# Transformer layer: LoRA-adapted multi-head attention, then a top-2 mixture of experts

A Trainium2 kernel in raw Bass, and a series of changes to it. Each change is traced through the code, then its result is given.

The kernel runs 16 batches of attention followed by 16 batches of expert layers, with one instruction stream per engine and semaphores as the only order between them. In attention iteration `i` the tensor engine issues, in 16 steps of 4 tiles, the scores of batch `i + 1` and the transposed scores of batch `i`. The vector engine takes row maxima from the first; the scalar engine takes exponentials of the second, which `weigh` multiplies with the values in `V32`. PSUM bank 7, `small`, serves projections and transposes one after another: `fill` awaits the `small_emptied` count of all earlier names in `small_uses`, and each emptying call awaits its `small_filled` count, `negmax_rest` by way of the `negmax_hi` count that `negate_max` raises after it. Score banks and transposed-score banks are rings of three, released through `max_taken` and `probs_ready`; the last batch uses the five banks of `LAST_BANKS` for its transposed scores.

## The inputs

The reference program's inputs, by name, type and shape:

~~~text
L0_attn_x: float32 [16, 512, 128]
L0_attn_Wq: float32 [128, 128]
L0_attn_bq: float32 [128]
L0_attn_Aq: float32 [8, 128]
L0_attn_Bq: float32 [128, 8]
L0_attn_Wk: float32 [128, 128]
L0_attn_bk: float32 [128]
L0_attn_Ak: float32 [8, 128]
L0_attn_Bk: float32 [128, 8]
L0_attn_Wv: float32 [128, 128]
L0_attn_bv: float32 [128]
L0_attn_Av: float32 [8, 128]
L0_attn_Bv: float32 [128, 8]
L0_attn_Wo: float32 [128, 128]
L0_attn_bo: float32 [128]
L0_attn_Ao: float32 [8, 128]
L0_attn_Bo: float32 [128, 8]
L0_attn_rezero: float32 [1]
L0_ffn_gate_w: float32 [128, 8]
L0_ffn_gate_b: float32 [8]
L0_ffn_w1: float32 [8, 128, 256]
L0_ffn_b1: float32 [8, 256]
L0_ffn_w2: float32 [8, 256, 128]
L0_ffn_b2: float32 [8, 128]
~~~

## The kernel

This version passes the check below. Parts that the changes do not touch are left out, as marked.

~~~python
from contextlib import ExitStack
import concourse.bass as bass
from concourse import mybir
F32 = mybir.dt.float32
F32R = mybir.dt.float32r
I32 = mybir.dt.int32
ALU = mybir.AluOpType
ACT = mybir.ActivationFunctionType
AX_X = mybir.AxisListType.X
P = 128
B = 16
S = 512
C = 128
H = 16
D = C // H
R = 8
E = 8
F = 256
TOP = 2
QT = S // P
G = 4
J = H // G
STEPS = G * QT
TILES = STEPS * J
FC = F // P
EPS = 1e-5
LORA_SCALE = 1.0 / R
QK_SCALE = float(1.0 / (D ** 0.5))
RSQRT_SEED = float(0x5F3759DF)
TURN = 2
PRING = 2
SRING = 3
GH = G // 2
PART_ROWS = J * D
POS_ROW = 3 * PART_ROWS
MAX_ROW = POS_ROW + 2 * J
ALL_ROWS = MAX_ROW + 2 * J
STACK_DMAS = 3 + 3 * J
MAX_DMAS = 16 * 2
NEWTON = 3
CTX_STEPS = (6, 7, 8, 11)
def hold(eng, sem, value, held):
    need(eng, sem, value)
    eng.sem_inc(held, 1)
class Trip:
    def __init__(self, eng, reg):
        self.eng, self.reg, self.gained = eng, reg, {}
    def since(self, sem, per_trip):
        key = (sem.name, per_trip)
        if key not in self.gained:
            self.gained[key] = self.eng.snap(self.reg * per_trip)
        return self.gained[key]
def need(eng, sem, value):
    if isinstance(value, tuple):
        trip, per_trip, plus = value
        assert plus > 0
        with eng.register() as target:
            eng.reg_add(target, trip.since(sem, per_trip), plus)
            eng.wait_ge(sem, target)
    elif value > 0:
        eng.wait_ge(sem, value)
def count(it, per, plus, turn=TURN):
    trip, c = it
    return per * c + plus if trip is None else (trip, turn * per, per * c + plus)
def later(it, n):
    return (it[0], it[1] + n)
def small_uses(i):
    if i == -1:
        return ["xn0", "q0", "k0", "v0", "xn1", "q1", "k1", "maxA"]
    if i == B:
        return ["ctx0", "ctx1", "ctx2", "ctx3", "attn", "out"]
    names = ["maxB"]
    if i + 1 < B:
        names += ["v"]
    if i + 2 < B:
        names += ["xn", "q", "k"]
    if i >= 1:
        names += ["ctx0", "ctx1", "ctx2"]
    if i + 1 < B:
        names += ["maxA"]
    if i >= 1:
        names += ["ctx3", "attn", "out"]
    return names
def small_count(it, name):
    trip, c = it
    n = sum(len(small_uses(i)) for i in range(-1, c)) + small_uses(c).index(name)
    return n if trip is None else (trip, TURN * len(small_uses(TURN)), n)
def then(value, n):
    return value[:2] + (value[2] + n,) if isinstance(value, tuple) else value + n
def chain(eng, step):
    eng.sem_clear(step)
    n = [0]
    def link(ins):
        n[0] += 1
        ins.then_inc(step, 1)
        eng.wait_ge(step, n[0])
    return link
def attention(nc, ctx, d, X1, shared):
    def sb(name, shape, dt=F32):
        return ctx.enter_context(nc.sbuf_tensor(name, shape, dt))
    def sem(name):
        return ctx.enter_context(nc.semaphore(name))
    ident = shared["ident"]
    WT = sb("WT", [P, 4, C])
    LA = shared["LA"]
    LB = sb("LB", [R, 4, C])
    qk_bias = sb("qk_bias", [P, 2])
    bv_all = sb("bv_all", [P, C])
    bo_all = sb("bo_all", [P, C])
    rezero = sb("rezero", [P, 1])
# ... lines 111 to 129 left out
    inv = sb("inv", [P, QT, H])
    attn = sb("attn", [P, QT, C])
    attnT = sb("attnT", [P, S])
    k_aug = [probs[32 * h:32 * h + ALL_ROWS - POS_ROW, :, :, :] for h in range(2)]
    q_aug = probs[64:64 + MAX_ROW - POS_ROW, 0, :, :]
    PS = shared["PS"]
    def ring(b, k):
        return (TILES * (b[1] % TURN) + k) % SRING
    def freed(b, k):
        at = ring(b, k)
        if k >= SRING:
            return count(b, TILES, k - SRING + 1)
        before = (None, b[1] + 1)
        last = max(n for n in range(TILES) if ring(before, n) == at)
        return count(b, TILES, last + 1 - TILES)
    sc_bank = lambda b, k: PS[:, ring(b, k), :]
    LAST_BANKS = (0, 1, 3, 4, 5)
    def st_bank(b, k):
        if b == (None, B - 1):
            return PS[:, LAST_BANKS[k % len(LAST_BANKS)], :]
        return PS[:, SRING + ring(b, k), :]
    def st_freed(b, k):
        if b != (None, B - 1):
            return freed(b, k)
        n = len(LAST_BANKS)
        return TILES * (B - 1) + (k - n + 1 if k >= n else 0 if k >= 2 else -SRING)
    ctx_bank = PS[:, 6, :]
    small = PS[:, 7, :]
# ... lines 158 to 177 left out
    negmax_hi = sem("negmax_hi")
    negmax_placed = [sem("negmaxA_placed"), sem("negmaxB_placed")]
    scores_ready = sem("scores_ready")
    max_taken = sem("max_taken")
    st_ready = sem("st_ready")
    probs_ready = sem("probs_ready")
# ... lines 184 to 186 left out
    def rows_of(it):
        trip, c = it
        if trip is None:
            return X1[:, QT * c:QT * (c + 1), :]
        return X1[:, bass.ds(trip.reg * (TURN * QT) + QT * c, QT), :]
    def xn_turned(it):
        trip, c = it
        if trip is None and c < 2:
            return then(small_count((None, -1), f"xn{c}"), 1)
        return then(small_count(later(it, -2), "xn"), 1)
    def projected(it, name):
        trip, c = it
        if trip is None and c < 2:
            return then(small_count((None, -1), f"{name}{c}"), 1)
        return then(small_count(later(it, -2), name), 1)
# ... lines 202 to 205 left out
    def schedule(eng, iteration):
        iteration((None, 0), 0)
        with eng.Fori(0, TRIPS, 1) as reg:
            trip = Trip(eng, reg)
            for c in range(1, 1 + TURN):
                iteration((trip, c), c)
        for i in range(1 + TURN * TRIPS, B):
            iteration((None, i), i)
    consts_ready = shared["ident_ready"]
    TRIPS = (B - 4) // TURN
    def head_of(k):
        return (k + 2) % J
    def attention_sync(sp):
        def load_x(it):
            need(sp, xn_ready, count(it, 1, 0))
            trip, c = it
            src = d["x"][c] if trip is None else d["x"][bass.ds(trip.reg * TURN + c, 1), :, :].rearrange("o t c -> (o t) c")
            sp.dma_start(x_in[:, :, :], src.rearrange("(q p) c -> p q c", p=P)).then_inc(x_loaded, 16)
        def stack(it, half):
            m = it[1] % TURN
            if it[1] >= TURN:
                hold(sp, qk_split, count(it, 2, 2), sp_held)
            else:
                sp.wait_ge(qk_split, 2 * it[1] + 1)
            if it[1] >= TURN:
                need(sp, st_ready, count(later(it, -TURN), TILES, TILES // 2 * (half + 1)))
            groups = slice(GH * half, GH * half + GH)
            rows = GH * PART_ROWS * half
            for n, part in enumerate((qk_hi[0], qk_hi[0], qk_lo[0])):
                r = PART_ROWS * n
                sp.dma_start(Qst[m][r:r + PART_ROWS, groups, :].bitcast(F32),
                             part[rows:rows + GH * PART_ROWS, :].bitcast(F32)).then_inc(stacked[half], 16)
            if it[1] < TURN:
                sp.wait_ge(qk_split, 2 * it[1] + 2)
            for n, part in enumerate((qk_hi[1], qk_lo[1], qk_hi[1])):
                for j in range(J):
                    r = PART_ROWS * n + D * j
                    src = rows + GH * D * j
                    sp.dma_start(Kst[m][r:r + D, j, groups, :].bitcast(F32),
                                 part[src:src + GH * D, :].bitcast(F32)).then_inc(stacked[half], 16)
        def place_negmax(it, half):
            m = it[1] % TURN
            turned = (later(it, -1), "maxA") if half == 0 else (it, "maxB")
            need(sp, small_emptied, then(small_count(*turned), 1))
            for n, part in enumerate((nm_hi[half], nm_lo[half])):
                r = MAX_ROW + J * n
                sp.dma_start(Qst[m][r:r + J, GH * half:GH * half + GH, :].bitcast(F32), part[:, :].bitcast(F32))\
                  .then_inc(negmax_placed[half], 16)
        load_x((None, 0))
        sp.dma_start(WT[:, :, :], d["WT"].rearrange("n i o -> i n o")).then_inc(weights_in, 16)
        sp.dma_start(LA[:, :, :], d["A"].rearrange("n r i -> r n i")).then_inc(weights_in, 16)
        sp.dma_start(LB[:, :, :], d["BT"].rearrange("n r o -> r n o")).then_inc(weights_in, 16)
        sp.dma_start(qk_bias[:, :], d["qk_bias"]).then_inc(weights_in, 16)
        sp.dma_start(bv_all[:, :], d["bv"].broadcast_to([P, C])).then_inc(weights_in, 16)
        sp.dma_start(bo_all[:, :], d["bo"].broadcast_to([P, C])).then_inc(weights_in, 16)
        sp.dma_start(rezero[:, :], d["rezero"].broadcast_to([P, 1])).then_inc(weights_in, 16)
        sp.dma_start(q_aug, d["q_aug"]).then_inc(consts_in, 16)
        for h in range(2):
            sp.dma_start(k_aug[h], d["k_aug"][:, 2 * h:2 * h + 2]).then_inc(consts_in, 16)
        sp.wait_ge(consts_in, 16 * 3)
        for m in range(TURN):
            sp.dma_start(Qst[m][POS_ROW:MAX_ROW, :, :].bitcast(F32), q_aug).then_inc(aug_placed, 16)
            for h in range(2):
                sp.dma_start(Kst[m][POS_ROW:ALL_ROWS, 2 * h:2 * h + 2, :, :].bitcast(F32), k_aug[h])\
                  .then_inc(aug_placed, 16)
        load_x((None, 1))
        for m in range(TURN):
            sp.wait_ge(k_clear[m], 1)
            stack((None, m), 0)
            if m == 0:
                load_x((None, 2))
            stack((None, m), 1)
        place_negmax((None, 0), 0)
        def iteration(it, i):
            if 1 <= i < B - 1:
                stack(later(it, 1), 1)
            if i == B - 1:
                sp.wait_ge(probs_used, STEPS * (B - 1))
                sp.dma_start(w1, d["w1"].rearrange("e c h -> c e h")).then_inc(experts_in, 16)
            place_negmax(it, 1)
            if i + 3 < B:
                load_x(later(it, 3))
            if i + 2 < B:
                stack(later(it, 2), 0)
            if i + 1 < B:
                place_negmax(later(it, 1), 0)
        schedule(sp, iteration)
    def attention_gpsimd(pool):
        pool.memset(Kst[0][0:POS_ROW, :, :, :].bitcast(F32), 0.0).then_inc(k_clear[0], 1)
        def layer_norm(it):
            link = chain(pool, pool_step)
            hold(pool, stats_ready, count(it, 1, 1), pool_held)
            var, y, a, b = (nr[:, n, :] for n in range(4))
            link(pool.tensor_scalar(var, mv[:, :, 1], EPS, None, ALU.add))
            link(pool.tensor_scalar(y.bitcast(I32), var.bitcast(I32), -0.5, RSQRT_SEED, ALU.mult, ALU.add))
            for _ in range(NEWTON):
                link(pool.tensor_tensor(a, y, y, ALU.mult))
                link(pool.tensor_tensor(b, a, var, ALU.mult))
                link(pool.tensor_scalar(a, b, -0.5, 1.5, ALU.mult, ALU.add))
                link(pool.tensor_tensor(y, y, a, ALU.mult))
            link(pool.tensor_scalar(b, mv[:, :, 0], -1.0, None, ALU.mult))
# ... lines 307 to 311 left out
            need(pool, normalised, count(it, 1, 1))
            if it[0] is None and it[1] == 0:
                pool.wait_ge(bias_ready, 1)
            X = rows_of(it)
# ... lines 316 to 318 left out
        def split(it):
            m = it[1] % TURN
            for t in range(2):
                hold(pool, small_emptied, projected(it, "qk"[t]), pool_held)
                if t == 0 and it[1] >= 1:
                    for half in range(2):
                        hold(pool, stacked[half], count(it, 16 * STACK_DMAS, 0), pool_held)
# ... lines 326 to 339 left out
        def iteration(it, i):
            if i + 2 < B:
                split(later(it, 2))
            if i + 3 < B:
                layer_norm(later(it, 3))
        schedule(pool, iteration)
        pool.wait_ge(experts_in, 16 * 3)
        pool.wait_ge(st_ready, TILES * (B - 1))
        pool.tensor_copy(shared["w1_hi"], w1).then_inc(w1_split, 1)
        pool.wait_ge(w1_split, 1)
# ... lines 350 to 353 left out
    def attention_tensor(pe, prepare):
        def fill(it, name, first=False):
            need(pe, small_emptied, small_count(it, name))
        def filled(ins):
            ins.then_inc(small_filled, 1)
        def turn_xn(it, b, name):
            need(pe, normalised, count(b, 1, 1))
            fill(it, name)
            for q in range(QT):
                last = pe.transpose(small[:, q * P:(q + 1) * P], xn[:, q, :], ident[:, :])
            filled(last)
        def project_qk(it, name, n):
            fill(it, name)
            filled(pe.matmul(small, WT[:, n, :], xnT[:, :], start=True, stop=True))
        def project_v(it, name):
            fill(it, name)
            for q in range(QT):
                last = pe.matmul(small[:, q * P:(q + 1) * P], xnT[:, q * P:(q + 1) * P], WT[:, 2, :],
                                 start=True, stop=True)
            filled(last)
        def turn_max(it, b, half, name):
            need(pe, max_taken, count(b, TILES, TILES // 2 * (half + 1)))
            fill(it, name)
            filled(pe.transpose(small[0:2 * J * QT, 0:P], rowmax[:, half, :, :].rearrange("p n q -> p (n q)"),
                                ident[:, :]))
        def turn_ctx(it, b, q, name):
            need(pe, ctx_copied, count(b, G, G))
            fill(it, name)
            m = b[1] % TURN
            for g in range(G):
                last = pe.transpose(small[:, g * P:(g + 1) * P], ctxT[m][:, g, q * P:(q + 1) * P], ident[:, :])
            filled(last)
        def turn_attn(it):
            fill(it, "attn")
            for q in range(QT):
                last = pe.transpose(small[:, q * P:(q + 1) * P], attn[:, q, :], ident[:, :])
            filled(last)
        def project_o(it):
            fill(it, "out")
            for q in range(QT):
                last = pe.matmul(small[:, q * P:(q + 1) * P], attnT[:, q * P:(q + 1) * P], WT[:, 3, :],
                                 start=True, stop=True)
            filled(last)
        def score(b, k):
            s, j = k // J, k % J
            g, q = s // QT, s % QT
            m = b[1] % TURN
            need(pe, max_taken, freed(b, k))
            pe.matmul(sc_bank(b, k), Qst[m][0:MAX_ROW, g, q * P:(q + 1) * P], Kst[m][0:MAX_ROW, j, g, :],
                      start=True, stop=True).then_inc(scores_ready, 1)
        def score_t(b, k):
            s, j = k // J, head_of(k)
            g, q = s // QT, s % QT
            m = b[1] % TURN
            need(pe, probs_ready, st_freed(b, k))
            pe.matmul(st_bank(b, k), Kst[m][0:ALL_ROWS, j, g, q * P:(q + 1) * P], Qst[m][0:ALL_ROWS, g, :],
                      start=True, stop=True).then_inc(st_ready, 1)
        def weigh(b, s):
            g, q = s // QT, s % QT
            m = b[1] % TURN
            need(pe, probs_ready, count(b, TILES, J * (s + 1)))
            if q == 0:
                need(pe, ctx_copied, count(b, G, g))
            for j in range(J):
                last = pe.matmul(ctx_bank[32 * j:32 * j + 32, :], V32[m][:, q, G * g + j, :],
                                 probs[:, s % PRING, j, :], start=(q == 0), stop=(q == QT - 1))
            last.then_inc(probs_used, 1)
        pe.wait_ge(weights_in, 16 * 7)
        for n in range(4):
            last = pe.matmul(small[:, n * C:(n + 1) * C], LA[:, n, :], LB[:, n, :], start=True, stop=True)
        last.then_inc(lora_done, 1)
        pe.wait_ge(consts_ready, 16)
        pe.wait_ge(weights_ready, 3)
        first = (None, -1)
        for b in range(2):
            turn_xn(first, (None, b), f"xn{b}")
            project_qk(first, f"q{b}", 0)
            project_qk(first, f"k{b}", 1)
            if b == 0:
                project_v(first, "v0")
        pe.wait_ge(aug_placed, 16 * 3 * TURN)
        b0 = (None, 0)
        for k in range(TILES):
            if k % (TILES // 2) == 0:
                pe.wait_ge(stacked[k // (TILES // 2)], 16 * STACK_DMAS)
            score(b0, k)
            if k == TILES // 2 + 4:
                turn_max(first, b0, 0, "maxA")
        def iteration(it, i):
            ahead = i + 1 < B
            b1, b2 = later(it, 1), later(it, 2)
            for s in range(STEPS):
                if ahead and s % (STEPS // 2) == 0:
                    need(pe, stacked[s // (STEPS // 2)], count(b1, 16 * STACK_DMAS, 16 * STACK_DMAS))
                if s == 0:
                    turn_max(it, it, 1, "maxB")
                    need(pe, negmax_placed[0], count(it, MAX_DMAS, MAX_DMAS))
                if s == 8:
                    need(pe, negmax_placed[1], count(it, MAX_DMAS, MAX_DMAS))
                if s == 2 and ahead:
                    project_v(it, "v")
                if i + 2 < B:
                    if s == 3:
                        turn_xn(it, b2, "xn")
                    if s == 4:
                        project_qk(it, "q", 0)
                    if s == 5:
                        project_qk(it, "k", 1)
                if i >= 1:
                    if s in CTX_STEPS:
                        q = CTX_STEPS.index(s)
                        turn_ctx(it, later(it, -1), q, f"ctx{q}")
                    if s == 12:
                        turn_attn(it)
                    if s == 13:
                        project_o(it)
                if s == 9 and ahead:
                    turn_max(it, b1, 0, "maxA")
                for j in range(J):
                    if ahead:
                        score(b1, J * s + j)
                    score_t(it, J * s + j)
                if s >= 1:
                    weigh(it, s - 1)
                elif i >= 1:
                    weigh(later(it, -1), STEPS - 1)
                if not ahead:
                    prepare(s)
        schedule(pe, iteration)
        last = (None, B - 1)
        weigh(last, STEPS - 1)
        end = (None, B)
        def tail(e):
            if e < QT:
                turn_ctx(end, last, e, f"ctx{e}")
            if e == QT:
                turn_attn(end)
            if e == QT + 1:
                project_o(end)
        return tail
    def attention_scalar(act, prepare):
        act.dma_start(ident[:, :], d["ident"]).then_inc(consts_ready, 16)
        def exp_tile(b, k):
            s, j = k // J, head_of(k)
            need(act, st_ready, count(b, TILES, k + 1))
            if k % J == 0:
                need(act, probs_used, count(b, STEPS, s - PRING + 1))
            act.activation(probs[:, s % PRING, j, :], st_bank(b, k), ACT.Exp).then_inc(probs_ready, 1)
        def copy_ctx(b, g):
            need(act, probs_used, count(b, STEPS, QT * (g + 1)))
            act.activation(ctxT[b[1] % TURN][:, g, :], ctx_bank, ACT.Copy).then_inc(ctx_copied, 1)
        def copy_small(it, name, out):
            need(act, small_filled, then(small_count(it, name), 1))
            act.activation(out, small, ACT.Copy).then_inc(small_emptied, 1)
        def copy_qk(it, b, name, t):
            need(act, small_filled, then(small_count(it, name), 1))
            need(act, qk_split, count(b, 2, t - 1))
            act.activation(qk_full[t][:, :], small, ACT.Identity, bias=qk_bias[:, t:t + 1],
                           scale=QK_SCALE if t == 0 else 1.0).then_inc(small_emptied, 1)
        def negate_max(it, b, half, name):
            need(act, small_filled, then(small_count(it, name), 1))
            need(act, negmax_placed[half], count(b, MAX_DMAS, 0))
            act.activation(nm_hi[half][:, :], small[0:2 * J * QT, 0:P], ACT.Copy, scale=-1.0).then_inc(negmax_hi, 1)
        act.wait_ge(consts_ready, 16)
        act.activation(zeros[:, :], ident[:, 0:1], ACT.Exp)
        act.wait_ge(weights_ready, 3)
        first = (None, -1)
        for b in range(2):
            copy_small(first, f"xn{b}", xnT[:, :])
            copy_qk(first, (None, b), f"q{b}", 0)
            copy_qk(first, (None, b), f"k{b}", 1)
        act.dma_start(shared["w2"][:, :, :, :], d["w2"].rearrange("e (k p) c -> p e k c", p=P)).then_inc(experts_in, 16)
        act.dma_start(shared["b1"][:, :], d["b1T"]).then_inc(experts_in, 16)
        negate_max(first, (None, 0), 0, "maxA")
        act.wait_ge(aug_placed, 16 * 3 * TURN)
        def iteration(it, i):
            b1, b2 = later(it, 1), later(it, 2)
            for s in range(STEPS):
                for j in range(J):
                    if j == 1:
                        if s >= 1 and s % QT == 1 and s > 1:
                            copy_ctx(it, s // QT - 1)
                        if s == 1 and i >= 1:
                            copy_ctx(later(it, -1), G - 1)
                    if j == 2:
                        if s == 0:
                            negate_max(it, it, 1, "maxB")
                        if i + 2 < B:
                            if s == 3:
                                copy_small(it, "xn", xnT[:, :])
                            if s == 4:
                                copy_qk(it, b2, "q", 0)
                            if s == 5:
                                copy_qk(it, b2, "k", 1)
                        if s == 9 and i + 1 < B:
                            negate_max(it, b1, 0, "maxA")
                        if s == 12 and i >= 1:
                            copy_small(it, "attn", attnT[:, :])
                    exp_tile(it, J * s + j)
                if i == B - 1:
                    prepare(s)
        schedule(act, iteration)
        copy_ctx((None, B - 1), G - 1)
        def tail(e):
            if e == QT:
                copy_small((None, B), "attn", attnT[:, :])
        return tail
    def attention_vector(dve, prepare):
        def statistics(it):
            dve.sem_clear(stats_step)
            need(dve, x_loaded, count(it, 16, 16))
            need(dve, xn_ready, count(it, 1, 0))
            for q in range(QT):
                last = dve.bn_stats(stats[:, q, :], x_in[:, q, :])
            last.then_inc(stats_step, 1)
            dve.wait_ge(stats_step, 1)
            for q in range(QT):
                last = dve.bn_aggr(mv[:, q, :], stats[:, q:q + 1, :])
            last.then_inc(stats_ready, 1)
        def take_max(b, k):
            s, j = k // J, k % J
            g, q = s // QT, s % QT
            need(dve, scores_ready, count(b, TILES, k + 1))
            col = 2 * j + g % 2
            dve.reduce_max(rowmax[:, g // 2, col, q:q + 1], sc_bank(b, k), AX_X).then_inc(max_taken, 1)
        def place_v(it, b, name):
            need(dve, small_filled, then(small_count(it, name), 1))
            m = b[1] % TURN
            need(dve, probs_used, count(b, STEPS, -STEPS))
            dve.tensor_tensor(V32[m][:, :, :, 0:D], small.rearrange("p (q h d) -> p q h d", q=QT, d=D),
                              bv_all[:, :].rearrange("p (h d) -> p h d", d=D).unsqueeze(1)
                              .to_broadcast([P, QT, H, D]), ALU.add).then_inc(small_emptied, 1)
        def negmax_rest(it, b, half, name):
            need(dve, negmax_hi, count(b, 2, half + 1))
            dve.scalar_tensor_tensor(out=nm_lo[half][:, :], in0=small[0:2 * J * QT, 0:P], scalar=-1.0,
                                     in1=nm_hi[half][:, :].bitcast(F32), op0=ALU.mult, op1=ALU.subtract)\
               .then_inc(small_emptied, 1)
        def scale_ctx(it, b, q, name):
            dve.sem_clear(inv_ready)
            need(dve, small_filled, then(small_count(it, name), 1))
            heads = small.rearrange("p (h r) -> p h r", r=32)
            dve.reciprocal(inv[:, q, :], heads[:, :, D]).then_inc(inv_ready, 1)
            dve.wait_ge(inv_ready, 1)
            dve.tensor_tensor(attn[:, q, :].rearrange("p (h d) -> p h d", d=D), heads[:, :, 0:D],
                              inv[:, q, :].unsqueeze(2).to_broadcast([P, H, D]), ALU.mult)\
               .then_inc(small_emptied, 1)
        def add_out(it, b):
            need(dve, small_filled, then(small_count(it, "out"), 1))
            X = rows_of(b)
            dve.tensor_tensor(X, small.rearrange("p (q c) -> p q c", q=QT), X, ALU.add).then_inc(small_emptied, 1)
        first = (None, -1)
        statistics((None, 0))
        dve.wait_ge(weights_in, 16 * 7)
        dve.wait_ge(lora_done, 1)
        dve.scalar_tensor_tensor(out=WT[:, :, :], in0=small.rearrange("p (n c) -> p n c", n=4), scalar=LORA_SCALE,
                                 in1=WT[:, :, :], op0=ALU.mult, op1=ALU.add).then_inc(weights_ready, 1)
        dve.tensor_scalar(bo_all[:, :], bo_all[:, :], rezero[:, 0:1], None, ALU.mult).then_inc(bias_ready, 1)
        dve.wait_ge(weights_ready, 1)
        dve.tensor_scalar(WT[:, 3, :], WT[:, 3, :], rezero[:, 0:1], None, ALU.mult).then_inc(weights_ready, 1)
        dve.tensor_scalar(qk_bias[:, 0:1], qk_bias[:, 0:1], QK_SCALE, None, ALU.mult).then_inc(weights_ready, 1)
        dve.memset(Kst[1][0:POS_ROW, :, :, :].bitcast(F32), 0.0).then_inc(k_clear[1], 1)
        for t in range(2):
            need(dve, small_emptied, then(small_count(first, f"{'qk'[t]}0"), 1))
            dve.tensor_copy(qk_hi[t][:, :], qk_full[t][:, :]).then_inc(first_hi, 1)
            dve.wait_ge(first_hi, t + 1)
            dve.tensor_tensor(qk_lo[t][:, :], qk_full[t][:, :], qk_hi[t][:, :].bitcast(F32), ALU.subtract)\
               .then_inc(qk_split, 1)
            if t == 0:
                statistics((None, 1))
        dve.wait_ge(v_clear, 2 * TURN)
        place_v(first, (None, 0), "v0")
        for k in range(TILES):
            if k == TILES // 4:
                statistics((None, 2))
            take_max((None, 0), k)
            if k == TILES // 2 + 6:
                negmax_rest(first, (None, 0), 0, "maxA")
        def iteration(it, i):
            b1 = later(it, 1)
            for s in range(STEPS):
                for j in range(J):
                    if j == 2:
                        if s == 1:
                            negmax_rest(it, it, 1, "maxB")
                        if s == 2 and i + 1 < B:
                            place_v(it, later(it, 1), "v")
                        if i >= 1:
                            if s in CTX_STEPS:
                                q = CTX_STEPS.index(s)
                                scale_ctx(it, later(it, -1), q, f"ctx{q}")
                            if s == 13:
                                add_out(it, later(it, -1))
                        if s == 10 and i + 1 < B:
                            negmax_rest(it, b1, 0, "maxA")
                        if s == 4 and i + 3 < B:
                            statistics(later(it, 3))
                    if i + 1 < B:
                        take_max(b1, J * s + j)
                if i == B - 1:
                    prepare(s)
        schedule(dve, iteration)
        end, last = (None, B), (None, B - 1)
        def tail(e):
            if e < QT:
                scale_ctx(end, last, e, f"ctx{e}")
            if e == QT + 2:
                add_out(end, last)
        return tail
    return attention_sync, attention_gpsimd, attention_tensor, attention_scalar, attention_vector
def experts(nc, ctx, d, X1, shared, out):
    def sb(name, shape, dt=F32):
        return ctx.enter_context(nc.sbuf_tensor(name, shape, dt))
    def sem(name):
        return ctx.enter_context(nc.semaphore(name))
    ident, PS, w1_hi, w1_lo, w2, b1 = (shared[n] for n in ("ident", "PS", "w1_hi", "w1_lo", "w2", "b1"))
    HRING, HTRING, YRING = 4, PRING * J // FC, 2
    gate_w = sb("gate_w", [P, E])
    gate_b = sb("gate_b", [P, E])
    b2 = sb("b2", [E, C])
    stats = sb("f_stats", [P, QT, 6])
    mv = sb("f_mv", [P, QT, 2])
    nr = sb("f_nr", [P, 4, QT])
    xn, xT, x_hi, x_lo = (shared[n] for n in ("xn", "xnT", "qk_hi", "qk_lo"))
# ... lines 677 to 709 left out
    SMALL = ("xn", "logits", "weight", "bias")
    BIAS_AFTER = 3
    HID = E * FC
    def at(it, per, plus):
        return count(it, per, plus, turn=2)
    def rows_of(it):
        trip, c = it
        if trip is None:
            return X1[:, QT * c:QT * (c + 1), :]
        return X1[:, bass.ds(trip.reg * (2 * QT) + QT * c, QT), :]
    def small_at(it, name):
        return at(it, len(SMALL), SMALL.index(name))
    def schedule(eng, batch):
        for i in range(2):
            batch((None, i), i)
        with eng.Fori(0, B // 2 - 2, 1) as reg:
            trip = Trip(eng, reg)
            for c in range(2, 4):
                batch((trip, c), c)
        for i in range(B - 2, B):
            batch((None, i), i)
    def experts_sync(sp):
        sp.dma_start(gate_w[:, :], d["gate_w"]).then_inc(gate_in, 16)
        sp.dma_start(gate_b[:, :], d["gate_b"].broadcast_to([P, E])).then_inc(gate_in, 16)
        sp.dma_start(b2[:, :], d["b2"]).then_inc(gate_in, 16)
        def batch(it, i):
            need(sp, y_added, at(it, E, E))
            trip, c = it
            dst = out[c] if trip is None else out[bass.ds(trip.reg * 2 + c, 1), :, :].rearrange("o t c -> (o t) c")
            sp.dma_start(dst.rearrange("(q p) c -> p q c", p=P), acc[c % 2][:, :, :]).then_inc(stored[c % 2], 16)
        schedule(sp, batch)
        for m in range(2):
            sp.wait_ge(stored[m], 16 * B // 2)
# ... lines 743 to 768 left out
        def prepare(it):
            layer_norm(it)
            split(it)
        prepare((None, 0))
        def batch(it, i):
            if i + 1 < B:
                prepare(later(it, 1))
        schedule(pool, batch)
    def experts_scalar(act):
        def copy_xT(it):
            need(act, small_filled, then(small_at(it, "xn"), 1))
            need(act, x_lo_ready, at(it, 1, 0))
            act.activation(xT[:, :], small, ACT.Copy).then_inc(small_emptied, 1)
        def exp_logits(it):
            need(act, logits_ready, at(it, 1, 1))
            act.activation(gates[:, 0, :, :], logits[:, :, :], ACT.Exp).then_inc(exps_ready, 1)
        def copy_weightT(it):
            need(act, small_filled, then(small_at(it, "weight"), 1))
            act.activation(weightT[:, :], small[0:E, :], ACT.Copy).then_inc(small_emptied, 1)
# ... lines 788 to 795 left out
        def prepare(s):
            if s == 12:
                copy_xT((None, 0))
            if s == 15:
                exp_logits((None, 0))
# ... lines 801 to 813 left out
        def run(tail):
            tail_of.append(tail)
            act.wait_ge(shared["experts_in"], 16 * 3)
            schedule(act, batch)
        tail_of = []
        return prepare, run
    def experts_vector(dve):
        def statistics(it):
            dve.sem_clear(stats_step)
            X = rows_of(it)
            need(dve, xn_ready, at(it, 1, 0))
            for q in range(QT):
                last = dve.bn_stats(stats[:, q, :], X[:, q, :])
            last.then_inc(stats_step, 1)
            dve.wait_ge(stats_step, 1)
            for q in range(QT):
                last = dve.bn_aggr(mv[:, q, :], stats[:, q:q + 1, :])
            last.then_inc(stats_ready, 1)
        def wide(x):
            return x.unsqueeze(2).to_broadcast([P, QT, E])
# ... lines 834 to 843 left out
        def gate_probs(it):
            link = chain(dve, gate_step)
            need(dve, exps_ready, at(it, 1, 1))
            link(dve.reduce_sum(tiny[:, 1, :], gates[:, 0, :, :], AX_X))
            link(dve.reciprocal(tiny[:, 2, :], tiny[:, 1, :]))
            link(dve.tensor_tensor(gates[:, 1, :, :], gates[:, 0, :, :], wide(tiny[:, 2, :]), ALU.mult))
# ... lines 850 to 861 left out
            dve.scalar_tensor_tensor(out=weight[it[1] % 2][:, :, :], in0=rank[:, :, :], scalar=float(TOP) - 0.5,
                                     in1=p, op0=ALU.is_lt, op1=ALU.mult).then_inc(weight_ready, 1)
        def add_bias(it):
            m = it[1] % 2
            need(dve, small_filled, then(small_at(it, "bias"), 1))
            need(dve, y_added, at(it, E, BIAS_AFTER))
            dve.tensor_tensor(acc[m][:, :, :], small.rearrange("p (q c) -> p q c", q=QT), acc[m][:, :, :], ALU.add)\
               .then_inc(small_emptied, 1)
        def add_expert(it, e):
            m = it[1] % 2
            need(dve, y_ready, at(it, E, e + 1))
            if e == 0:
                need(dve, weight_ready, at(it, 1, 1))
                need(dve, stored[m], (it[0], 16, 16 * (it[1] // 2)) if it[0] else 16 * (it[1] // 2))
            elif e == BIAS_AFTER:
                need(dve, small_emptied, then(small_at(it, "bias"), 1))
            else:
                need(dve, y_added, at(it, E, e))
            before = acc[m] if e else rows_of(it)
            for q in range(QT):
                last = dve.scalar_tensor_tensor(out=acc[m][:, q, :], in0=y_bank(e)[:, q * C:(q + 1) * C],
                                                scalar=weight[m][:, q, e:e + 1], in1=before[:, q, :],
                                                op0=ALU.mult, op1=ALU.add)
            last.then_inc(y_added, 1)
        first = (None, 0)
        def prepare(s):
            if s == 4:
                statistics(first)
            if s == 14:
                dve.memset(beats[:, :, :, :], 0.0).then_inc(beats_clear, 1)
                dve.wait_ge(beats_clear, 1)
                dve.wait_ge(gate_in, 48)
                statistics(later(first, 1))
                gate_logits(first)
                gate_probs(first)
                gate_rank(first)
        def batch(it, i):
            nxt = later(it, 1)
            for e in range(E):
                if i == 0:
                    tail_of[0](e)
                if e >= 1:
                    add_expert(it, e - 1)
                elif i >= 1:
                    add_expert(later(it, -1), E - 1)
                if e == BIAS_AFTER:
                    add_bias(it)
                if i + 1 < B:
                    if e == 5 and i + 2 < B:
                        statistics(later(it, 2))
                    if e == 6:
                        gate_logits(nxt)
                    if e == 7:
                        gate_probs(nxt)
                        gate_rank(nxt)
        def run(tail):
            tail_of.append(tail)
            schedule(dve, batch)
            add_expert((None, B - 1), E - 1)
        tail_of = []
        return prepare, run
    def experts_tensor(pe):
        def filled(ins):
            ins.then_inc(small_filled, 1)
        def turn_xn(it):
            need(pe, xn_ready, at(it, 1, 1))
            need(pe, small_emptied, small_at(it, "xn"))
            for q in range(QT):
                last = pe.transpose(small[:, q * P:(q + 1) * P], xn[:, q, :], ident[:, :])
            filled(last)
        def gate(it):
            need(pe, small_emptied, small_at(it, "logits"))
            for q in range(QT):
                last = pe.matmul(small[:, q * E:(q + 1) * E], xT[:, q * P:(q + 1) * P], gate_w[:, :],
                                 start=True, stop=True)
            filled(last)
        def turn_weight(it):
            need(pe, weight_ready, at(it, 1, 1))
            need(pe, small_emptied, small_at(it, "weight"))
            for q in range(QT):
                last = pe.transpose(small[0:E, q * P:(q + 1) * P], weight[it[1] % 2][:, q, :], ident[:, :])
            filled(last)
        def bias(it):
            need(pe, small_emptied, small_at(it, "bias"))
            for q in range(QT):
                last = pe.matmul(small[:, q * P:(q + 1) * P], weightT[:, q * P:(q + 1) * P], b2[:, :],
                                 start=True, stop=True)
            filled(last)
# ... lines 950 to 968 left out
        def prepare(s):
            if s == 11:
                turn_xn(first)
            if s == 13:
                pe.wait_ge(gate_in, 48)
                gate(first)
        def batch(it, i):
            nxt = later(it, 1)
            need(pe, x_lo_ready, at(it, 1, 1))
            for e in range(E):
# ... lines 979 to 985 left out
                if e >= 1:
                    expert_out(it, e - 1)
                elif i >= 1:
                    expert_out(later(it, -1), E - 1)
                if i + 1 < B:
# ... lines 991 to 994 left out
        def run(tail):
            tail_of.append(tail)
            pe.wait_ge(shared["w1_split"], 2)
            schedule(pe, batch)
            expert_out((None, B - 1), E - 1)
# ... lines 1000 to 1002 left out
def layer(nc, d, out):
    with ExitStack() as ctx:
        def sb(name, shape, dt=F32):
            return ctx.enter_context(nc.sbuf_tensor(name, shape, dt))
        X1 = sb("X1", [P, B * QT, C])
        shared = {
# ... lines 1009 to 1019 left out
            "PS": ctx.enter_context(nc.psum_tensor("PS", [P, 8, S], F32)),
            "experts_in": ctx.enter_context(nc.semaphore("experts_in")),
            "w1_split": ctx.enter_context(nc.semaphore("w1_split")),
            "ident_ready": ctx.enter_context(nc.semaphore("ident_ready")),
# ... lines 1024 to 1032 left out
        def _(sp):
            att_sync(sp)
            exp_sync(sp)
        @block.gpsimd
        def _(pool):
            att_gpsimd(pool)
            exp_gpsimd(pool)
        @block.tensor
        def _(pe):
            prepare, run = exp_tensor(pe)
            run(att_tensor(pe, prepare))
        @block.scalar
        def _(act):
            prepare, run = exp_scalar(act)
            run(att_scalar(act, prepare))
        @block.vector
        def _(dve):
            prepare, run = exp_vector(dve)
            run(att_vector(dve, prepare))
# ... lines 1052 to 1062 left out
def kernel(**inputs):
# ... lines 1064 to 1087 left out
    for name, a in arrays.items():
        sent["in_" + name] = np.ascontiguousarray(a)
        d[name] = nc.dram_tensor("in_" + name, a.shape, mybir.dt.from_np(a.dtype), kind="ExternalInput").ap()
    out = nc.dram_tensor("out", (B, S, C), F32, kind="ExternalOutput").ap()
# ... lines 1092 to 1095 left out
~~~

## The check

Each version is built for the chip and then run in the instruction-level simulator with its race detector on. The run must end, and the outputs must be finite and agree with the reference within bounds. A version can fail by a data race (a PSUM bank conflict among them), a semaphore race, a deadlock, NaN or inf, wrong values, a read of memory that it has not written, or a refusal by the build. The simulator fills memory that was never written with NaN and refuses most reads of bytes that still belong to an earlier tile.

## Change 1, to the kernel above

~~~diff
--- before.py
+++ after.py
@@ -633,15 +633,15 @@
             for s in range(STEPS):
                 for j in range(J):
                     if j == 2:
-                        if s == 1:
+                        if s == 2:
                             negmax_rest(it, it, 1, "maxB")
-                        if s == 2 and i + 1 < B:
+                        if s == 3 and i + 1 < B:
                             place_v(it, later(it, 1), "v")
                         if i >= 1:
                             if s in CTX_STEPS:
                                 q = CTX_STEPS.index(s)
                                 scale_ctx(it, later(it, -1), q, f"ctx{q}")
-                            if s == 13:
+                            if s == 14:
                                 add_out(it, later(it, -1))
                         if s == 10 and i + 1 < B:
                             negmax_rest(it, b1, 0, "maxA")
~~~

The change moves three vector-engine calls on `small` one step later: `negmax_rest` for "maxB" to step 2, `place_v` to step 3 and `add_out` to step 14. Two things are to be checked: whether every `scores_ready` count awaited before `negmax_rest` is reached without the `small_emptied` count that `project_v` awaits, and whether `add_out` empties `small` before the next batch's `turn_max` fills it.

In iteration 0 the tensor engine runs `turn_max(it, it, 1, "maxB")` in step 0, and `project_v` opens step 2 with a fill of "v". `small_uses(-1)` holds eight names and "maxB" is the ninth use, so that fill awaits `small_emptied` 9. Only `negmax_rest` for "maxB" adds the ninth count. It now stands at step 2, `j == 2`, behind `take_max(b1, J * s + j)` for tiles 8 and 9, which await `scores_ready` 73 and 74.

The tensor engine issues score 8 of batch 1 only after `project_v`. Up to there it has issued 64 scores of batch 0 and 8 of batch 1, so `scores_ready` stays at 72. The vector engine waits for 73, the tensor engine waits for 9 with the count at 8, and neither moves.

`add_out` in step 14 stands behind tiles 56 and 57, which that step issues. No fill lies between `project_o` in step 13 and the next batch's `turn_max`, whose count includes "out", so that place is ordered. The circle at `project_v` stops the program.

Verdict: it deadlocks.

Result: the version deadlocked.

~~~text
DeadlockException: Deadlock detected!
simulate(): machine quiescent with 52 timeline(s) still parked — deadlock:
  core 0 I-1364: parked on DeviceAcquire { device: Engine { engine: PE, component: WAIT_STAGE }, role: OTHER, parts: DeviceParts { mask: 65535, mode: 0 } }
  core 0 I-1364: parked on SemWait { wait: SyncWait { sync_type: semaphore, id: 123, ant_name: Some("small_emptied"), wait_mode: sem_ge_imm, wait_value: Some(9), wait_reg: None }, receive_overhead_ns: 29 }
  core 0 I-1365: parked on DeviceAcquire { device: Engine { engine: PE, component: WAIT_STAGE }, role: OTHER, parts: DeviceParts { mask: 65535, mode: 0 } }
  core 0 I-1366: parked on DeviceAcquire { device: Engine { engine: PE, component: WAIT_STAGE }, role: OTHER, parts: DeviceParts { mask: 65535, mode: 0 } }
[cut]
~~~

## Change 2, to the kernel above

~~~diff
--- before.py
+++ after.py
@@ -38,7 +38,7 @@
 STACK_DMAS = 3 + 3 * J
 MAX_DMAS = 16 * 2
 NEWTON = 3
-CTX_STEPS = (6, 7, 8, 11)
+CTX_STEPS = (7, 8, 11, 12)
 def hold(eng, sem, value, held):
     need(eng, sem, value)
     eng.sem_inc(held, 1)
@@ -75,11 +75,11 @@
     if i + 2 < B:
         names += ["xn", "q", "k"]
     if i >= 1:
-        names += ["ctx0", "ctx1", "ctx2"]
+        names += ["ctx0", "ctx1"]
     if i + 1 < B:
         names += ["maxA"]
     if i >= 1:
-        names += ["ctx3", "attn", "out"]
+        names += ["ctx2", "ctx3", "attn", "out"]
     return names
 def small_count(it, name):
     trip, c = it
@@ -445,27 +445,30 @@
             for s in range(STEPS):
                 if ahead and s % (STEPS // 2) == 0:
                     need(pe, stacked[s // (STEPS // 2)], count(b1, 16 * STACK_DMAS, 16 * STACK_DMAS))
+                if s == 1:
+                    turn_max(it, it, 1, "maxB")
+                if s == 0 and not ahead:
+                    need(pe, max_taken, TILES * B)
                 if s == 0:
-                    turn_max(it, it, 1, "maxB")
                     need(pe, negmax_placed[0], count(it, MAX_DMAS, MAX_DMAS))
                 if s == 8:
                     need(pe, negmax_placed[1], count(it, MAX_DMAS, MAX_DMAS))
-                if s == 2 and ahead:
+                if s == 3 and ahead:
                     project_v(it, "v")
                 if i + 2 < B:
-                    if s == 3:
+                    if s == 4:
                         turn_xn(it, b2, "xn")
-                    if s == 4:
+                    if s == 5:
                         project_qk(it, "q", 0)
-                    if s == 5:
+                    if s == 6:
                         project_qk(it, "k", 1)
                 if i >= 1:
                     if s in CTX_STEPS:
                         q = CTX_STEPS.index(s)
                         turn_ctx(it, later(it, -1), q, f"ctx{q}")
-                    if s == 12:
+                    if s == 13:
                         turn_attn(it)
-                    if s == 13:
+                    if s == 14:
                         project_o(it)
                 if s == 9 and ahead:
                     turn_max(it, b1, 0, "maxA")
@@ -536,18 +539,18 @@
                         if s == 1 and i >= 1:
                             copy_ctx(later(it, -1), G - 1)
                     if j == 2:
-                        if s == 0:
+                        if s == 1:
                             negate_max(it, it, 1, "maxB")
                         if i + 2 < B:
-                            if s == 3:
+                            if s == 4:
                                 copy_small(it, "xn", xnT[:, :])
-                            if s == 4:
+                            if s == 5:
                                 copy_qk(it, b2, "q", 0)
-                            if s == 5:
+                            if s == 6:
                                 copy_qk(it, b2, "k", 1)
                         if s == 9 and i + 1 < B:
                             negate_max(it, b1, 0, "maxA")
-                        if s == 12 and i >= 1:
+                        if s == 13 and i >= 1:
                             copy_small(it, "attn", attnT[:, :])
                     exp_tile(it, J * s + j)
                 if i == B - 1:
@@ -633,19 +636,19 @@
             for s in range(STEPS):
                 for j in range(J):
                     if j == 2:
-                        if s == 1:
+                        if s == 2:
                             negmax_rest(it, it, 1, "maxB")
-                        if s == 2 and i + 1 < B:
+                        if s == 3 and i + 1 < B:
                             place_v(it, later(it, 1), "v")
                         if i >= 1:
                             if s in CTX_STEPS:
                                 q = CTX_STEPS.index(s)
                                 scale_ctx(it, later(it, -1), q, f"ctx{q}")
-                            if s == 13:
+                            if s == 14:
                                 add_out(it, later(it, -1))
                         if s == 10 and i + 1 < B:
                             negmax_rest(it, b1, 0, "maxA")
-                        if s == 4 and i + 3 < B:
+                        if s == 5 and i + 3 < B:
                             statistics(later(it, 3))
                     if i + 1 < B:
                         take_max(b1, J * s + j)
@@ -887,7 +890,7 @@
         def prepare(s):
             if s == 4:
                 statistics(first)
-            if s == 14:
+            if s == 15:
                 dve.memset(beats[:, :, :, :], 0.0).then_inc(beats_clear, 1)
                 dve.wait_ge(beats_clear, 1)
                 dve.wait_ge(gate_in, 48)
~~~

The change moves most uses of `small` one step later, puts "ctx2" after "maxA" in `small_uses`, and adds a `max_taken` wait for the last batch. Two things are to be checked: whether all engines fill and empty `small` in the order `small_uses` lists, and whether `score_t` in the last batch writes a bank of `LAST_BANKS` only after `take_max` has read it.

For a full batch the list reads maxB, v, xn, q, k, ctx0, ctx1, maxA, ctx2, ctx3, attn, out. The tensor engine fills these in steps 1, 3, 4, 5, 6, 7, 8, 9, 11, 12, 13 and 14. Batches 0, 14 and 15 drop names and keep the order. Each emptying call stands at `j == 2` of the filling step, except `negmax_rest`, which stands in steps 2 and 10. Of the tensor engine's work in its own step, an engine awaits ahead of it only tiles `J * s` and `J * s + 1`; `exp_tile` and `copy_ctx` await `weigh` calls of earlier steps. The next fill lies in a later step, so these tiles are issued before it and no circle forms.

`LAST_BANKS` begins with banks 0 and 1, which hold scores 62 and 63 of batch 15: (64 + 62) % 3 = 0 and (64 + 63) % 3 = 1. In iteration 15 `score_t` writes them in step 0, while `turn_max` now comes in step 1. The added `need(pe, max_taken, TILES * B)` precedes those writes and awaits 1024, a count that only the last of 16 × 64 `take_max` calls completes. For bank 3 `st_freed` awaits `probs_ready` 960, all of batch 14.

Verdict: it passes the check.

Result: the version passed the check.

## Change 3, on top of change 2

~~~diff
--- before.py
+++ after.py
@@ -36,6 +36,9 @@
 MAX_ROW = POS_ROW + 2 * J
 ALL_ROWS = MAX_ROW + 2 * J
 STACK_DMAS = 3 + 3 * J
+EARLY_LAG = 12
+EARLY = STEPS - EARLY_LAG
+REST = (4, 5, 6, 7, None, 8, 9, None, 10, 11, None, 12, 13, None, 14, 15)
 MAX_DMAS = 16 * 2
 NEWTON = 3
 CTX_STEPS = (7, 8, 11, 12)
@@ -62,6 +65,8 @@
 def count(it, per, plus, turn=TURN):
     trip, c = it
     return per * c + plus if trip is None else (trip, turn * per, per * c + plus)
+def transposed_step(i, s):
+    return s if i else REST[s]
 def later(it, n):
     return (it[0], it[1] + n)
 def small_uses(i):
@@ -274,8 +279,9 @@
             stack((None, m), 0)
             if m == 0:
                 load_x((None, 2))
+            else:
+                place_negmax((None, 0), 0)
             stack((None, m), 1)
-        place_negmax((None, 0), 0)
         def iteration(it, i):
             if 1 <= i < B - 1:
                 stack(later(it, 1), 1)
@@ -436,22 +442,30 @@
         for k in range(TILES):
             if k % (TILES // 2) == 0:
                 pe.wait_ge(stacked[k // (TILES // 2)], 16 * STACK_DMAS)
+            t = k // J - EARLY_LAG
             score(b0, k)
-            if k == TILES // 2 + 4:
+            if k == TILES // 2 + 3:
                 turn_max(first, b0, 0, "maxA")
+            if t >= 0:
+                if t == 0 and k % J == 0:
+                    pe.wait_ge(negmax_placed[0], MAX_DMAS)
+                score_t(b0, J * t + k % J)
+                if t >= 1 and k % J == J - 1:
+                    weigh(b0, t - 1)
         def iteration(it, i):
             ahead = i + 1 < B
             b1, b2 = later(it, 1), later(it, 2)
             for s in range(STEPS):
+                t = transposed_step(i, s)
                 if ahead and s % (STEPS // 2) == 0:
                     need(pe, stacked[s // (STEPS // 2)], count(b1, 16 * STACK_DMAS, 16 * STACK_DMAS))
                 if s == 1:
                     turn_max(it, it, 1, "maxB")
                 if s == 0 and not ahead:
                     need(pe, max_taken, TILES * B)
-                if s == 0:
+                if t == 0:
                     need(pe, negmax_placed[0], count(it, MAX_DMAS, MAX_DMAS))
-                if s == 8:
+                if t == STEPS // 2:
                     need(pe, negmax_placed[1], count(it, MAX_DMAS, MAX_DMAS))
                 if s == 3 and ahead:
                     project_v(it, "v")
@@ -475,11 +489,12 @@
                 for j in range(J):
                     if ahead:
                         score(b1, J * s + j)
-                    score_t(it, J * s + j)
-                if s >= 1:
-                    weigh(it, s - 1)
-                elif i >= 1:
+                    if t is not None:
+                        score_t(it, J * t + j)
+                if t == 0:
                     weigh(later(it, -1), STEPS - 1)
+                elif t is not None:
+                    weigh(it, t - 1)
                 if not ahead:
                     prepare(s)
         schedule(pe, iteration)
@@ -529,14 +544,17 @@
         act.dma_start(shared["b1"][:, :], d["b1T"]).then_inc(experts_in, 16)
         negate_max(first, (None, 0), 0, "maxA")
         act.wait_ge(aug_placed, 16 * 3 * TURN)
+        for k in range(J * EARLY):
+            exp_tile((None, 0), k)
         def iteration(it, i):
             b1, b2 = later(it, 1), later(it, 2)
             for s in range(STEPS):
+                t = transposed_step(i, s)
                 for j in range(J):
-                    if j == 1:
-                        if s >= 1 and s % QT == 1 and s > 1:
-                            copy_ctx(it, s // QT - 1)
-                        if s == 1 and i >= 1:
+                    if j == 1 and t is not None and t % QT == 1:
+                        if t > 1:
+                            copy_ctx(it, t // QT - 1)
+                        else:
                             copy_ctx(later(it, -1), G - 1)
                     if j == 2:
                         if s == 1:
@@ -552,7 +570,8 @@
                             negate_max(it, b1, 0, "maxA")
                         if s == 13 and i >= 1:
                             copy_small(it, "attn", attnT[:, :])
-                    exp_tile(it, J * s + j)
+                    if t is not None:
+                        exp_tile(it, J * t + j)
                 if i == B - 1:
                     prepare(s)
         schedule(act, iteration)
@@ -629,7 +648,7 @@
             if k == TILES // 4:
                 statistics((None, 2))
             take_max((None, 0), k)
-            if k == TILES // 2 + 6:
+            if k == TILES // 2 + 5:
                 negmax_rest(first, (None, 0), 0, "maxA")
         def iteration(it, i):
             b1 = later(it, 1)
~~~

The change runs the first four transposed-score steps of batch 0 during its scoring pass and spreads the other twelve over iteration 0 through `REST`. Two things are to be checked: whether `negmax_placed[0]` can reach `MAX_DMAS` while the tensor engine waits for it before the first `score_t`, and whether each early `weigh` reads `V32[0]` only after `place_v` has filled it.

The new wait for `negmax_placed[0]` stands at k = 48, behind `score(b0, k)`. `turn_max` at k = 35 awaits `max_taken` 32 and `small_emptied` 7. `negate_max` precedes the early `exp_tile` loop, and `negmax_rest` follows `take_max` 37, whose `scores_ready` 38 comes before k = 48. It raises `small_emptied` to 8, as `place_negmax((None, 0), 0)` requires. Ahead of that call `stack((None, 1), 0)` awaits `qk_split` 4; `split` for batch 1 holds on `small_emptied` 6 and 7 and `stacked` 240. None of these needs a transposed score. Two DMAs of 16 give `MAX_DMAS`, 32.

"v0" is the fourth name of `small_uses(-1)`, and the fourth `small_emptied` count is attached to the instruction of `place_v` that writes `V32[0]`. The Trainium skill's PSUM page states that such an increment fires on completion. The tensor engine awaits 4 before it fills "xn1", ahead of every score, so `weigh` at k = 55, 59 and 63 reads finished values. Those first two calls also give `probs_used` 1 and 2, which `exp_tile` 8 and 12 await.

Verdict: it passes the check.

Result: the version passed the check.

## Change 4, on top of change 2

~~~diff
--- before.py
+++ after.py
@@ -75,7 +75,7 @@
     if i + 2 < B:
         names += ["xn", "q", "k"]
     if i >= 1:
-        names += ["ctx0", "ctx1"]
+        names += ["ctx0", "ctx1", "ctx2"]
     if i + 1 < B:
         names += ["maxA"]
     if i >= 1:
~~~

The change adds "ctx2" to the names that `small_uses` lists before "maxA" for batches with `i >= 1`, and leaves the names after "maxA" as they were. Two things are to be checked: whether the length of each batch's list equals its number of increments of `small_emptied`, and whether the index of "maxA" equals the number of fills of `small` made before it in the batch.

For a full batch the list now has thirteen entries, with "ctx2" at index 7 and again after "maxA". The engines still fill and empty `small` twelve times, with one `small_emptied` increment each. So the counts of batch 2 start one too high, and those of each later batch one higher still. Batch 1 meets the other place first: its counts start at 8 + 6 = 14, from the unaltered lists of -1 and 0.

In iteration 1 "maxA" has index 8, so `turn_max` in step 9 awaits `small_emptied` 14 + 8 = 22. Before it the tensor engine has filled maxB, v, xn, q, k, ctx0 and ctx1, seven uses. All seven are emptied by step 8, which gives 21.

A twenty-second increment needs a twenty-second fill, and that is the one being held. The fill of "ctx2" stands in step 11, behind it. The scalar engine waits at `exp_tile` 36 for `st_ready` 64 + 37 = 101, and the vector engine at `take_max` 36 for `scores_ready` 165; both tiles are issued after `turn_max` in step 9. All three engines stand still.

Verdict: it deadlocks.

Result: the version deadlocked.

~~~text
DeadlockException: Deadlock detected!
simulate(): machine quiescent with 8 timeline(s) still parked — deadlock:
  Core 0: PE waits for ACT, ACT waits for PE.
  The program has branches, so an instruction said to be still to come may never run.
  Core 0: PE is stuck at I-2124 (Matmult, kernel.py:377): small_emptied (Sem123) is 21 and must be >= 22. ACT I-5728 (Activation, kernel.py:510) adds 1 on each pass of its loop, and ACT is stuck in that loop at I-5837; 57 more instructions would add to it.
  Core 0: ACT is stuck at I-5837 (RegisterAlu, just before kernel.py:504): st_ready (Sem129) is 100 and must be >= 101. PE I-1704 (Matmult, kernel.py:409) adds 1 on each pass of its loop, and PE is stuck in that loop at I-2124; 319 more instructions would add to it.
[cut]
~~~

## Change 5, on top of change 2

~~~diff
--- before.py
+++ after.py
@@ -38,7 +38,7 @@
 STACK_DMAS = 3 + 3 * J
 MAX_DMAS = 16 * 2
 NEWTON = 3
-CTX_STEPS = (7, 8, 11, 12)
+CTX_STEPS = (6, 7, 8, 11)
 def hold(eng, sem, value, held):
     need(eng, sem, value)
     eng.sem_inc(held, 1)
~~~

The change sets `CTX_STEPS` to `(6, 7, 8, 11)`, so `turn_ctx` and `scale_ctx` run at those steps while `small_uses` stays as it is. Two things are to be checked: whether the scalar engine can empty "k" from `small` in step 6 before that step's `score_t` calls are issued, and whether "ctx2" and "maxA" are filled in the order `small_uses` lists.

In step 6 of iteration 1 the tensor engine calls `project_qk(it, "k", 1)` and then, with 6 in `CTX_STEPS`, `turn_ctx` for "ctx0". Both precede the loop that issues the step's `score` and `score_t`. Counts of batch 1 start at 8 + 6 = 14 and "ctx0" has index 5, so its fill awaits `small_emptied` 19. Emptied so far are maxB, v, xn and q, which gives 18. The nineteenth comes from `copy_qk(it, b2, "k", 1)` in step 6 at `j == 2`, behind `exp_tile` 24 and 25. Tile 24 awaits `st_ready` 64 + 25 = 89. Through step 5 the tensor engine has issued 64 + 24 = 88, and the next one lies behind `turn_ctx`. The tensor engine waits for the scalar engine to empty "k", and the scalar engine waits for tile 24.

The order is a second fault: "ctx2" is filled in step 8 and "maxA" in step 9, while `small_uses` lists "maxA" first. The fill of "ctx2" awaits 22 after only 21 uses. Step 6 comes earlier in the same iteration, so the program stops there.

Verdict: it deadlocks.

Result: the version deadlocked.

~~~text
DeadlockException: Deadlock detected!
simulate(): machine quiescent with 14 timeline(s) still parked — deadlock:
  Core 0: PE waits for ACT, ACT waits for PE.
  The program has branches, so an instruction said to be still to come may never run.
  Core 0: PE is stuck at I-1981 (Matmult, kernel.py:384): small_emptied (Sem123) is 18 and must be >= 19. ACT I-5728 (Activation, kernel.py:510) adds 1 on each pass of its loop, and ACT is stuck in that loop at I-5773; 57 more instructions would add to it.
  Core 0: ACT is stuck at I-5773 (RegisterAlu, just before kernel.py:504): st_ready (Sem129) is 88 and must be >= 89. PE I-1704 (Matmult, kernel.py:409) adds 1 on each pass of its loop, and PE is stuck in that loop at I-1981; 319 more instructions would add to it.
[cut]
~~~
